# Transformer layer: normalisation, causal multi-head attention, and routed plus shared expert feed-forward

A Trainium2 kernel in raw Bass, and a series of changes to it. Each change is traced through the code, then its result is given.

The kernel loops over 16 heads in pairs, and each head passes through 20 slots, one for each group of a 512-column query block and a pair of key tiles. In a slot the Tensor engine forms scores for one group and the probability-value product for the group three slots back, Scalar takes the exponentials, and Vector or Pool subtracts to get the low parts of split operands. Background tasks in the same slots prepare the next head (projections, row maxima and the shift row) and transpose and project the output of finished query blocks, all through a two-bank PSUM ring. Each engine runs its own program, and semaphores such as `bg_ready`, `bg_drained`, `qk_hi_ready` and `attn_ready` order them by count. A second phase normalises again, computes router weights and runs the shared and routed experts over the same buffers.

## The inputs

The reference program's inputs, by name, type and shape:

~~~text
L0_attn_x: float32 [1, 2048, 128]
L0_attn_qkv_w: float32 [128, 16, 192]
L0_attn_qkv_b: float32 [16, 192]
L0_attn_out_w: float32 [16, 64, 128]
L0_attn_out_b: float32 [128]
L0_ffn_gate_w: float32 [8, 128]
L0_ffn_expert_gate: float32 [8, 352, 128]
L0_ffn_expert_up: float32 [8, 352, 128]
L0_ffn_expert_down: float32 [8, 128, 352]
L0_ffn_shared_gate: float32 [352, 128]
L0_ffn_shared_up: float32 [352, 128]
L0_ffn_shared_down: float32 [128, 352]
~~~

## The kernel

This version passes the check below. Parts that the changes do not touch are left out, as marked.

~~~python
from contextlib import ExitStack
import concourse.bass as bass
from concourse import mybir
F32, F32R = mybir.dt.float32, mybir.dt.float32r
F16, BF16, U32 = mybir.dt.float16, mybir.dt.bfloat16, mybir.dt.uint32
ALU, ACT = mybir.AluOpType, mybir.ActivationFunctionType
AX_X = mybir.AxisListType.X
P = 128
T = 2048
BLK = 512
NB = T // BLK
NT = T // P
H, D = 16, 64
PAIRS = H // 2
VW = 2 * D + 1
GROUPS = [(b, p) for b in range(NB) for p in range(2 * (b + 1))]
NG = len(GROUPS)
PRING, STRING, BGRING = 4, 2, 2
LAG = 3
EPS = 1e-5
NEG = -1.0e30
P_SCALE_LN = 2.772588722239781
F, FC = 352, 3
EXPERTS = 8
SHARED = EXPERTS
STEPS = NB * FC
HRING = 4
FLAG = 3
V_SLOTS = (5, 7, 9, 11)
MAX_FROM, MAX_TO, SHIFT_SLOT = 2, 18, 18
def ends_block(n):
    b, p = GROUPS[n]
    return p == 2 * b + 1
def spread(units, tasks):
    order, done = [], 0
    for k, unit in enumerate(units):
        order.append(unit)
        upto = -(-len(tasks) * (k + 1) // len(units))
        order += tasks[done:upto]
        done = upto
    return order
SUB_ON_DVE = (0, 2, 4, 7, 10, 13, 17)
def sub_on_pool(n):
    return n not in SUB_ON_DVE
def background(s, first, last):
    slots = [[] for _ in range(NG)]
    if not (last and s == 1):
        for k in range(4):
            slots[k].append(("qk", k))
            slots[V_SLOTS[k]].append(("v", k))
        chunks = [("max", t, c) for t in range(NT) for c in range((t + 4) // 4)]
        share = [0.6 if ends_block(n) else 1.0 for n in range(MAX_FROM, MAX_TO)]
        room, n = 0.0, MAX_FROM - 1
        for task in chunks:
            while room < 0.5:
                n += 1
                room += len(chunks) * share[n - MAX_FROM] / sum(share)
            slots[n].append(task)
            room -= 1.0
        slots[SHIFT_SLOT].append(("shift",))
    if s == 0 and not first:
        slots[4].append(("att_t", 3))
        slots[7].append(("att_y", 3))
    if s == 1:
        for b, n in ((0, 6), (1, 10), (2, 16)):
            slots[n].append(("att_t", b))
            slots[n + 3].append(("att_y", b))
    return slots
def count(slots):
    return sum(map(len, slots))
PROLOGUE = sum((s for s in background(1, False, False)), [])
PROLOGUE = [t for t in PROLOGUE if not t[0].startswith("att")]
N_FIRST = count(background(0, True, False)) + count(background(1, True, False))
N_LOOP = count(background(0, False, False)) + count(background(1, False, False))
N_LAST = count(background(0, False, True)) + count(background(1, False, True))
TAIL = [("att_t", 3), ("att_y", 3)]
BG_TOTAL = len(PROLOGUE) + N_FIRST + N_LOOP * (PAIRS - 2) + N_LAST + len(TAIL)
assert N_LOOP % BGRING == 0
def bg_base(i, first):
    return len(PROLOGUE) if first else (i - 1) * N_LOOP + (len(PROLOGUE) + N_FIRST)
def bg_bank(k_static):
    return k_static % BGRING
def wait(eng, sem, value):
    if not isinstance(value, int) or value > 0:
        eng.wait_ge(sem, value)
def layer_kernel(nc, x_t, qkv_w, qk_bias_in, v_bias, out_w, out_bias, gate_w_t, ffn_w, out_t):
    ctx = ExitStack()
    with ctx:
        def sb(name, shape, dtype):
            return ctx.enter_context(nc.sbuf_tensor(name, shape, dtype))
        def psum(name, shape, dtype):
            return ctx.enter_context(nc.psum_tensor(name, shape, dtype))
        def sem(name):
            return ctx.enter_context(nc.semaphore(name))
# ... lines 95 to 160 left out
        comb_dram = nc.dram_tensor("comb_dram", [EXPERTS, T], F32, kind="Internal").ap()
# ... lines 162 to 176 left out
        res_ready = sem("res_ready")
        st_ready, exp_done = sem("st_ready"), sem("exp_done")
        lo_dve, lo_pool = sem("lo_dve"), sem("lo_pool")
        p_used, rden_ready, pv_drained, attn_ready = sem("p_used"), sem("rden_ready"), sem("pv_drained"), sem("attn_ready")
        evac_self = sem("evac_self")
        bg_ready, bg_drained = sem("bg_ready"), sem("bg_drained")
        qk_hi_ready, k_dup_landed = sem("qk_hi_ready"), sem("k_dup_landed")
        q_dup_landed = [sem(f"q_dup_landed{b}") for b in range(NB)]
        q_lo_ready, k_lo_ready = sem("q_lo_ready"), sem("k_lo_ready")
        v_hi_ready, v_lo_ready = sem("v_hi_ready"), sem("v_lo_ready")
        neg_max_ready, shift_landed = sem("neg_max_ready"), sem("shift_landed")
        att_hi_ready, att_lo_ready = sem("att_hi_ready"), sem("att_lo_ready")
        logits_ready, router_max, router, router_exp, comb_ready = sem("logits_ready"), sem("router_max"), sem("router"), sem("router_exp"), sem("comb_ready")
        comb_t_ready, comb_t_copied, comb_stored = sem("comb_t_ready"), sem("comb_t_copied"), sem("comb_stored")
        e_landed = [sem(f"e_landed{s}") for s in range(2)]
        w_tok_landed, xw_ready, xw_hi_ready, xw_lo_ready = sem("w_tok_landed"), sem("xw_ready"), sem("xw_hi_ready"), sem("xw_lo_ready")
# ... lines 193 to 196 left out
        N_CONST = 12
        pool_per_head = sum(sub_on_pool(n) for n in range(NG))
        dve_per_head = NG - pool_per_head
        def lo_sem(G_head, n):
            if sub_on_pool(n):
                return lo_pool, G_head * pool_per_head + sum(sub_on_pool(k) for k in range(n + 1))
            return lo_dve, G_head * dve_per_head + sum(not sub_on_pool(k) for k in range(n + 1))
        def columns(n):
            b, p = GROUPS[n]
            return (256 if p == 2 * b + 1 else 0), BLK
        def blk(b):
            return slice(b * BLK, (b + 1) * BLK)
        def tile(t):
            return slice(t * P, (t + 1) * P)
        def max_width(t, c):
            return min(BLK, P * (t + 1) - BLK * c)
        def v_quad(slot, q, lo, hi):
            return v_parts[slot][:, 4 * q:4 * q + 4, lo:hi]
        def pairs(eng, body):
            body(0, True, False)
            with eng.Fori(1, PAIRS - 1) as i:
                body(i, False, False)
            body(PAIRS - 1, False, True)
        def passes(eng, body):
            body(0, 1, True, False)
            with eng.Fori(0, 3) as j:
                body(j * 2 + 1, 0, False, False)
                body(j * 2 + 2, 1, False, False)
            body(7, 0, False, False)
            body(8, 1, False, True)
        block = ctx.enter_context(nc.Block())
        @block.sync
        def _(sp):
            for b in range(NB):
                sp.dma_start(res[:, blk(b)], x_t[:, blk(b)]).then_inc(x_landed, 16)
            sp.dma_start(obias[:], out_bias).then_inc(small_landed, 16)
            sp.dma_start(gate_w[:], gate_w_t).then_inc(small_landed, 16)
            def head_weights(h, s):
                hs = bass.ds(h, 1)
                sp.dma_start(w_raw[s][:], qkv_w[:, hs, :].rearrange("e h d -> e (h d)")).then_inc(head_w_landed[s], 16)
                sp.dma_start(qk_bias[s][:], qk_bias_in[hs, :, :].rearrange("o p c -> (o p) c")).then_inc(head_w_landed[s], 16)
                sp.dma_start(vb[s][:], v_bias[hs, :].broadcast_to([P, D])).then_inc(head_w_landed[s], 16)
            def dup_and_shift(h, s, shift_count):
                for b in range(NB):
                    sp.wait_ge(qk_hi_ready, h * NB + b + 1)
                    sp.dma_start(q_hihi[s][D:P, blk(b)].bitcast(F32), q_hihi[s][0:D, blk(b)].bitcast(F32)
                                 ).then_inc(q_dup_landed[b], 16)
                sp.dma_start(k_hi_one[s][0:D, :].bitcast(F32), k_lohi[s][D:P, :].bitcast(F32)).then_inc(k_dup_landed, 16)
                sp.wait_ge(bg_drained, shift_count)
                sp.dma_start(q_lo_shift[s][D:D + 1, :].bitcast(F32),
                             shift_row[:, :].bitcast(F32)).then_inc(shift_landed, 16)
            head_weights(0, 0)
            head_weights(1, 1)
            dup_and_shift(0, 0, len(PROLOGUE))
            def body(i, first, last):
                base = bg_base(i, first)
                for s in range(2):
                    h = i * 2 + s
                    tasks = sum(background(s, first, last), [])
                    sp.wait_ge(st_ready, h * NG + 1)
                    if s == 0:
                        wait(sp, wo_lo_ready, i)
                        sp.dma_start(wo_raw[:], out_w[bass.ds(i * P, P), :]).then_inc(wo_landed, 16)
                    if not last:
                        head_weights(h + 2, s)
                    if not (last and s == 1):
                        dup_and_shift(h + 1, 1 - s, base + tasks.index(("shift",)) + 1)
                    base = base + len(tasks)
            pairs(sp, body)
            def expert_weights(p, s, expert):
                sp.dma_start(e_raw[s][:], ffn_w[bass.ds(expert, 1), :, :].rearrange("o p w -> (o p) w")
                             ).then_inc(e_landed[s], 16)
            expert_weights(0, 1, SHARED)
            expert_weights(1, 0, 0)
            sp.wait_ge(comb_t_copied, 4)
            sp.dma_start(comb_dram, comb_t).then_inc(comb_stored, 16)
            sp.wait_ge(comb_stored, 16)
            def body(p, s, first, last):
                if last:
                    return
                if not first:
                    sp.wait_ge(xw_ready, p * NB)
                sp.dma_start(w_tok[:], comb_dram[bass.ds(p, 1), :].broadcast_to([P, T])
                             ).then_inc(w_tok_landed, 16)
                if isinstance(p, int) and p >= 7:
                    return
                sp.wait_ge(e_hi_ready, p + 1)
                sp.wait_ge(e_lo_ready, p + 1)
                expert_weights(p + 2, s, p + 1)
            passes(sp, body)
            for b in range(NB):
                done = (out_copied_act, out_copied_dve)[b % 2]
                sp.wait_ge(done, b // 2 + 1)
                sp.dma_start(out_t[:, blk(b)], xn[:, blk(b)]).then_inc(out_stored, 16)
            sp.wait_ge(out_stored, 16 * NB)
        @block.gpsimd
        def _(pool):
# ... lines 294 to 313 left out
            def v_low(h, s, q):
                pool.wait_ge(v_hi_ready, h * 4 + q + 1)
                nc.gpsimd.tensor_tensor(v_quad(s, q, D + 1, VW), v32[:, q % 2], v_quad(s, q, 0, D),
                                        ALU.subtract).then_inc(v_lo_ready, 1)
            def background_task(task, k, h, s, pair):
                if task[0] == "qk":
                    b = task[1]
                    pool.wait_ge(qk_hi_ready, h * NB + b + 1)
                    nc.gpsimd.tensor_tensor(q_lo_shift[s][0:D, blk(b)], qk32[0:D, b % 2], q_hihi[s][0:D, blk(b)],
                                            ALU.subtract).then_inc(q_lo_ready, 1)
                elif task[0] == "v":
                    v_low(h, s, task[1])
                elif task[0] == "att_t":
                    pool.wait_ge(att_hi_ready, pair * NB + task[1] + 1)
                    nc.gpsimd.tensor_tensor(att_lo[:], att32[:], att_hi[:], ALU.subtract).then_inc(att_lo_ready, 1)
            for task in PROLOGUE:
                background_task(task, None, 0, 0, None)
            def p_low(h, n):
                G = h * NG + n
                lo, hi = columns(n)
                pool.wait_ge(exp_done, G + 1)
                ring = n % PRING
                a = prob[:, ring].rearrange("p (k c) -> p k c", k=2)[:, :, lo:hi]
                b = p_hi[:, ring].rearrange("p (k c) -> p k c", k=2)[:, :, lo:hi]
                o = p_lo[:, ring].rearrange("p (k c) -> p k c", k=2)[:, :, lo:hi]
                nc.gpsimd.tensor_tensor(o, a, b, ALU.subtract).then_inc(lo_pool, 1)
            def normalise(h, s, n):
                b = GROUPS[n][0]
                B = h * NB + b
                pool.wait_ge(rden_ready, B + 1)
                nc.gpsimd.tensor_tensor(pv_sum[:], pv32[:, :, 0:D], pv32[:, :, D + 1:VW], ALU.add
                                        ).then_inc(evac_self, 1)
                pool.wait_ge(evac_self, B + 1)
                nc.gpsimd.tensor_tensor(attn[:, 4 * b:4 * b + 4, s * D:(s + 1) * D], pv_sum[:],
                                        rden[:].broadcast_to([P, 4, D]), ALU.mult).then_inc(attn_ready, 1)
            def body(i, first, last):
                for s in range(2):
                    h = i * 2 + s
                    slots = background(s, first, last)
                    for n in range(NG):
                        m = (n - LAG - 1) % NG
                        if ends_block(m) and not (first and s == 0 and m > n):
                            normalise(h if m < n else h - 1, s if m < n else 1 - s, m)
                        for task in slots[n]:
                            if task[0] != "att_t":
                                background_task(task, None, h + 1, 1 - s, i if s else i - 1)
                        if sub_on_pool(n):
                            p_low(h, n)
                        for task in slots[n - 1] if n else []:
                            if task[0] == "att_t":
                                background_task(task, None, h + 1, 1 - s, i if s else i - 1)
            pairs(pool, body)
            normalise(H - 1, 1, NG - 1)
            background_task(TAIL[0], None, None, None, PAIRS - 1)
        @block.scalar
        def _(act):
            def layer_norm(turn):
                for b in range(NB):
                    act.wait_ge(ln_centered, turn * NB + b + 1)
                    nc.scalar.activation(sq[:, blk(b)], xn[:, blk(b)], ACT.Square).then_inc(ln_sq, 1)
                for b in range(NB):
                    act.wait_ge(ln_var, turn * NB + b + 1)
                    nc.scalar.activation(std[:, blk(b)], y_bank[b], ACT.Sqrt, bias=eps[:]).then_inc(ln_std, 1)
                for b in range(NB):
                    act.wait_ge(xn_ready, turn * NB + b + 1)
                    nc.scalar.copy(xn_hi[:, blk(b)], xn[:, blk(b)]).then_inc(xn_hi_ready, 1)
            def split_head_weights(h, s, landed):
                act.wait_ge(head_w_landed[s], landed)
                nc.scalar.copy(w_hi[s][:], w_raw[s][:, 0:2 * D]).then_inc(w_hi_ready, 1)
            def background_task(task, k, bank, h, s):
                if task[0] == "qk":
                    b = task[1]
                    act.wait_ge(bg_drained, k + 1)
                    nc.scalar.copy(q_hihi[s][0:D, blk(b)], qk32[0:D, b % 2])
                    nc.scalar.copy(k_lohi[s][D:P, blk(b)], qk32[D:P, b % 2]).then_inc(qk_hi_ready, 1)
                elif task[0] == "v":
                    q = task[1]
                    act.wait_ge(bg_drained, k + 1)
                    nc.scalar.copy(v_quad(s, q, 0, D), v32[:, q % 2]).then_inc(v_hi_ready, 1)
                elif task[0] == "att_t":
                    act.wait_ge(bg_drained, k + 1)
                    nc.scalar.copy(att_hi[:], att32[:]).then_inc(att_hi_ready, 1)
            def exps(h, n):
                G = h * NG + n
                lo, hi = columns(n)
                act.wait_ge(st_ready, G + 1)
                wait(act, p_used, G - PRING + 1)
                src = st[:, n % STRING, :, lo:hi]
                o32 = prob[:, n % PRING].rearrange("p (k c) -> p k c", k=2)[:, :, lo:hi]
                o16 = p_hi[:, n % PRING].rearrange("p (k c) -> p k c", k=2)[:, :, lo:hi]
                nc.scalar.activation(o32, src, ACT.Exp, bias=p_bias[:], scale=D ** -0.5)
                nc.scalar.activation(o16, src, ACT.Exp, bias=p_bias[:], scale=D ** -0.5).then_inc(exp_done, 1)
            act.wait_ge(consts, N_CONST)
            layer_norm(0)
            split_head_weights(0, 0, 48)
            split_head_weights(1, 1, 48)
            for k, task in enumerate(PROLOGUE):
                background_task(task, k, bg_bank(k), 0, 0)
            def body(i, first, last):
                base, at = bg_base(i, first), bg_base(0 if first else 1, first)
                late = None
                for s in range(2):
                    h = i * 2 + s
                    slots = background(s, first, last)
                    for n in range(NG):
                        exps(h, n)
                        for task in slots[n]:
                            if task[0] == "att_t":
                                late = (task, base, bg_bank(at), h + 1, 1 - s)
                            else:
                                background_task(task, base, bg_bank(at), h + 1, 1 - s)
                            base, at = base + 1, at + 1
                        if late and not any(t[0] == "att_t" for t in slots[n]):
                            background_task(*late)
                            late = None
                        if n == 10 and not last:
                            split_head_weights(h + 2, s, (i + 2) * 48)
                        if n == 10 and s == 0:
                            act.wait_ge(wo_landed, i * 16 + 16)
                            wait(act, bg_drained, base)
                            nc.scalar.copy(wo_hi[:], wo_raw[:]).then_inc(wo_hi_ready, 1)
            pairs(act, body)
            k = BG_TOTAL - 2
            background_task(TAIL[0], k, bg_bank(k), None, None)
            layer_norm(1)
            act.wait_ge(router, 1)
            nc.scalar.activation(pr[:], lg[:], ACT.Exp).then_inc(router_exp, 1)
            for b in range(NB):
                act.wait_ge(comb_t_ready, 1)
                nc.scalar.copy(comb_t[:, blk(b)], mean_bank[b][0:EXPERTS, :]).then_inc(comb_t_copied, 1)
            def expert_hi(p, s, landed):
                act.wait_ge(e_landed[s], landed)
                nc.scalar.copy(e_hi[s][:, 0:3 * FC * P], e_raw[s][:]).then_inc(e_hi_ready, 1)
            def hidden_hi(Q, q):
                act.wait_ge(h_ready, Q + 1)
                wait(act, down_done, Q - HRING + 1)
                nc.scalar.copy(h_hi[:, q % HRING], h32[q % HRING]).then_inc(h_hi_ready, 1)
            expert_hi(0, 1, 16)
            def body(p, s, first, last):
                for q in range(STEPS):
                    Q = p * STEPS + q
                    act.wait_ge(gu_ready, Q + 1)
                    nc.scalar.activation(silu[q % HRING], st[:, q % 2, 0, :], ACT.Silu).then_inc(silu_done, 1)
                    if not (first and q == 0):
                        hidden_hi(Q - 1, (q - 1) % STEPS)
                    if last:
                        continue
                    if q == 2:
                        wait(act, down_done, p * STEPS)
                        expert_hi(p + 1, 1 - s, e_count(p, s))
                    if 3 <= q < 3 + NB:
                        b = q - 3
                        act.wait_ge(xw_ready, p * NB + b + 1)
                        nc.scalar.copy(xw_hi[1 - s][:, blk(b)], xw32[:, b % 2]).then_inc(xw_hi_ready, 1)
            def e_count(p, s):
                return (p + 1) * 8 + 16 if s == 0 else (p + 2) * 8
            passes(act, body)
            hidden_hi(9 * STEPS - 1, STEPS - 1)
            for b in (0, 2):
                act.wait_ge(down_done, 8 * STEPS + FC * (b + 1))
                nc.scalar.copy(xn[:, blk(b)], y_bank[b]).then_inc(out_copied_act, 1)
        @block.vector
        def _(dve):
            def layer_norm(turn):
# ... lines 478 to 481 left out
                for b in range(NB):
                    dve.wait_ge(ln_std, turn * NB + b + 1)
                    nc.vector.reciprocal(std[:, blk(b)], std[:, blk(b)]).then_inc(ln_rstd, 1)
                    dve.wait_ge(ln_rstd, turn * NB + b + 1)
                    nc.vector.tensor_tensor(xn[:, blk(b)], xn[:, blk(b)], std[:, blk(b)], ALU.mult
# ... lines 487 to 491 left out
            def split_head_weights(h, s):
                dve.wait_ge(w_hi_ready, h + 1)
                nc.vector.tensor_tensor(w_lo[s][:], w_raw[s][:, 0:2 * D], w_hi[s][:], ALU.subtract
                                        ).then_inc(w_lo_ready, 1)
            def background_task(task, k, bank, h, s, maxes, att):
                dve.wait_ge(bg_ready, k + 1)
                if task[0] == "qk":
                    b = task[1]
                    wait(dve, q_lo_ready, h * NB + b - 1)
                    wait(dve, k_lo_ready, h * NB + b - 1)
                    nc.vector.tensor_scalar(qk32[:, b % 2], bg[:, bank], qk_bias[s][:, 0:1], None, ALU.add
                                            ).then_inc(bg_drained, 1)
                elif task[0] == "v":
                    q = task[1]
                    wait(dve, v_lo_ready, h * 4 + q - 1)
                    nc.vector.tensor_tensor(v32[:, q % 2], bg[:, bank].rearrange("p (r c) -> p r c", r=4)[:, :, D:P],
                                            vb[s][:].unsqueeze(1).broadcast_to([P, 4, D]), ALU.add
                                            ).then_inc(bg_drained, 1)
                elif task[0] == "max":
                    t, c = task[1:]
                    nc.vector.tensor_reduce(row_max[:, t, c:c + 1], bg[:, bank, 0:max_width(t, c)], AX_X,
                                            ALU.max).then_inc(bg_drained, 1)
                    if (t, c) == (NT - 1, NB - 1):
                        dve.wait_ge(bg_drained, k + 1)
                        nc.vector.tensor_reduce(neg_max[:], row_max[:], AX_X, ALU.max, negate=True
                                                ).then_inc(neg_max_ready, 1)
                elif task[0] == "shift":
                    wait(dve, shift_landed, h * 16)
                    nc.vector.tensor_copy(shift_row[:], bg[0:NT, bank, 0:P]).then_inc(bg_drained, 1)
                elif task[0] == "att_t":
                    wait(dve, att_lo_ready, att * NB + task[1])
                    nc.vector.tensor_copy(att32[:], bg[:, bank]).then_inc(bg_drained, 1)
                elif task[0] == "att_y":
                    b = task[1]
                    nc.vector.tensor_tensor(res[:, blk(b)], res[:, blk(b)], bg[:, bank], ALU.add
                                            ).then_inc(bg_drained, 1)
            def p_low(h, n):
                G = h * NG + n
                lo, hi = columns(n)
                dve.wait_ge(exp_done, G + 1)
                ring = n % PRING
                a = prob[:, ring].rearrange("p (k c) -> p k c", k=2)[:, :, lo:hi]
                b = p_hi[:, ring].rearrange("p (k c) -> p k c", k=2)[:, :, lo:hi]
                o = p_lo[:, ring].rearrange("p (k c) -> p k c", k=2)[:, :, lo:hi]
                nc.vector.tensor_tensor(o, a, b, ALU.subtract).then_inc(lo_dve, 1)
            def key_low(h, s, b):
                dve.wait_ge(qk_hi_ready, h * NB + b + 1)
                nc.vector.tensor_tensor(k_lohi[s][0:D, blk(b)], qk32[D:P, b % 2], k_lohi[s][D:P, blk(b)],
                                        ALU.subtract).then_inc(k_lo_ready, 1)
            def after(h, s, task, queue):
                if queue:
                    key_low(h, s, queue.pop())
                if task[0] == "qk":
                    queue.append(task[1])
            def evacuate(h, n, s):
                b = GROUPS[n][0]
                B = h * NB + b
                wait(dve, attn_ready, B)
                dve.wait_ge(p_used, h * NG + n + 1)
                nc.vector.tensor_copy(pv32[:].rearrange("p (a j) c -> p a j c", a=2), pv4).then_inc(pv_drained, 1)
                dve.wait_ge(pv_drained, B + 1)
                nc.vector.reciprocal(rden[:], pv32[:, :, D:D + 1]).then_inc(rden_ready, 1)
            for s in range(2):
                nc.vector.memset(k_hi_one[s][D:D + 1, :].bitcast(F32), 1.0).then_inc(consts, 1)
            dve.wait_ge(x_landed, 16 * NB)
            layer_norm(0)
            dve.wait_ge(small_landed, 32)
            dve.wait_ge(consts, N_CONST)
            nc.vector.tensor_scalar(res[:], res[:], obias[:, 0:1], None, ALU.add).then_inc(res_ready, 1)
            dve.wait_ge(res_ready, 1)
            split_head_weights(0, 0)
            split_head_weights(1, 1)
            queue = []
            for k, task in enumerate(PROLOGUE):
                background_task(task, k, bg_bank(k), 0, 0, None, None)
                after(0, 0, task, queue)
            def body(i, first, last):
                base, at = bg_base(i, first), bg_base(0 if first else 1, first)
                for s in range(2):
                    h = i * 2 + s
                    slots = background(s, first, last)
                    for n in range(NG):
                        m = (n - LAG - 1) % NG
                        if ends_block(m) and not (first and s == 0 and m > n):
                            evacuate(h if m < n else h - 1, m, s if m < n else 1 - s)
                        m = (n - 1) % NG
                        units = [None]
                        if not sub_on_pool(m) and not (first and s == 0 and n == 0):
                            units.append((p_low, h if n else h - 1, m))
                        for item in spread(units, slots[n]):
                            if item is None:
                                continue
                            if callable(item[0]):
                                item[0](*item[1:])
                                continue
                            background_task(item, base, bg_bank(at), h + 1, 1 - s, None, i if s else i - 1)
                            after(h + 1, 1 - s, item, queue)
                            base, at = base + 1, at + 1
                        if n == 10 and not last:
                            split_head_weights(h + 2, s)
                        if n == 10 and s == 0:
                            dve.wait_ge(wo_hi_ready, i + 1)
                            nc.vector.tensor_tensor(wo_lo[:], wo_raw[:], wo_hi[:], ALU.subtract
                                                    ).then_inc(wo_lo_ready, 1)
            pairs(dve, body)
            if not sub_on_pool(NG - 1):
                p_low(H - 1, NG - 1)
            evacuate(H - 1, NG - 1, 1)
            for k, task in zip((BG_TOTAL - 2, BG_TOTAL - 1), TAIL):
                background_task(task, k, bg_bank(k), None, None, None, PAIRS - 1)
            layer_norm(1)
            steps = [0]
            def own(ins):
                steps[0] += 1
                ins.then_inc(router, 1)
                dve.wait_ge(router, steps[0])
            dve.wait_ge(logits_ready, 1)
            logits = st[:, 0, 0, 0:NT * EXPERTS].rearrange("p (t e) -> p t e", e=EXPERTS)
            nc.vector.tensor_reduce(lg_max[:, :, 0], logits, AX_X, ALU.max).then_inc(router_max, 1)
            dve.wait_ge(router_max, 1)
            own(nc.vector.tensor_tensor(lg[:], logits, lg_max[:].broadcast_to([P, NT, EXPERTS]), ALU.subtract))
# ... lines 613 to 633 left out
            def expert_lo(p, s):
                dve.wait_ge(e_hi_ready, p + 1)
                nc.vector.tensor_tensor(e_lo[s][:, 0:3 * FC * P], e_raw[s][:], e_hi[s][:, 0:3 * FC * P],
                                        ALU.subtract).then_inc(e_lo_ready, 1)
            def hidden_lo(Q, q):
                dve.wait_ge(h_hi_ready, Q + 1)
                nc.vector.tensor_tensor(h_lo[:, q % HRING], h32[q % HRING], h_hi[:, q % HRING],
                                        ALU.subtract).then_inc(h_lo_ready, 1)
            def weighted_input(p, b):
                if b == 0:
                    dve.wait_ge(w_tok_landed, p * 16 + 16)
                wait(dve, xw_lo_ready, p * NB + b - 1)
                nc.vector.tensor_tensor(xw32[:, b % 2], xn[:, blk(b)], w_tok[:, blk(b)], ALU.mult
                                        ).then_inc(xw_ready, 1)
            def weighted_lo(p, s, b):
                dve.wait_ge(xw_hi_ready, p * NB + b + 1)
                nc.vector.tensor_tensor(xw_lo[s][:, blk(b)], xw32[:, b % 2], xw_hi[s][:, blk(b)], ALU.subtract
                                        ).then_inc(xw_lo_ready, 1)
            expert_lo(0, 1)
            def body(p, s, first, last):
                for q in range(STEPS):
                    Q = p * STEPS + q
                    dve.wait_ge(silu_done, Q + 1)
                    nc.vector.tensor_tensor(h32[q % HRING], silu[q % HRING], st[:, q % 2, 1, :], ALU.mult
                                            ).then_inc(h_ready, 1)
                    if not (first and q == 0):
                        hidden_lo(Q - 1, (q - 1) % STEPS)
                    if last:
                        continue
                    if q == 3:
                        expert_lo(p + 1, 1 - s)
                    if 4 <= q < 4 + NB:
                        weighted_lo(p, 1 - s, q - 4)
                    if 2 <= q < 2 + NB:
                        weighted_input(p, q - 2)
            passes(dve, body)
            hidden_lo(9 * STEPS - 1, STEPS - 1)
            for b in (1, 3):
                dve.wait_ge(down_done, 8 * STEPS + FC * (b + 1))
                nc.vector.tensor_copy(xn[:, blk(b)], y_bank[b]).then_inc(out_copied_dve, 1)
        @block.tensor
        def _(pe):
            def mm3(out, w_hi_ap, w_lo_ap, x_hi_ap, x_lo_ap, start, stop, skip=False):
                nc.tensor.matmul(out, w_hi_ap, x_hi_ap, start=start, stop=False, skip_group_check=skip)
                nc.tensor.matmul(out, w_hi_ap, x_lo_ap, start=False, stop=False, skip_group_check=skip)
                return nc.tensor.matmul(out, w_lo_ap, x_hi_ap, start=False, stop=stop, skip_group_check=skip)
            def layer_norm(turn):
                for b in range(NB):
                    if turn == 0:
                        pe.wait_ge(x_landed, 16 * NB)
                    nc.tensor.matmul(mean_bank[b], ones_mean[:], res[:, blk(b)], start=True, stop=True
                                     ).then_inc(ln_mean, 1)
                for b in range(NB):
                    pe.wait_ge(ln_sq, turn * NB + b + 1)
                    nc.tensor.matmul(y_bank[b], ones_mean[:], sq[:, blk(b)], start=True, stop=True
                                     ).then_inc(ln_var, 1)
            def background_task(task, k, bank, h, s, pair):
                wait(pe, bg_drained, k - BGRING + 1)
                if task[0] == "qk":
                    b = task[1]
                    if b == 0:
                        pe.wait_ge(w_lo_ready, h + 1)
                    mm3(bg[:, bank], w_hi[s][:], w_lo[s][:], xn_hi[:, blk(b)], xn_lo[:, blk(b)], True, True
                        ).then_inc(bg_ready, 1)
                elif task[0] == "v":
                    for r in range(4):
                        mm = nc.tensor.matmul(bg[:, bank, tile(r)], xn[:, tile(4 * task[1] + r)],
                                              w_raw[s][:, D:3 * D], start=True, stop=True)
                    mm.then_inc(bg_ready, 1)
                elif task[0] == "max":
                    t, c = task[1:]
                    if t % 4 == 0 and c == 0:
                        pe.wait_ge(q_dup_landed[t // 4], h * 16 + 16)
                        pe.wait_ge(k_lo_ready, h * NB + t // 4 + 1)
                    width = max_width(t, c)
                    wide = max(256, width)
                    diagonal = c == t // 4
                    mm = nc.tensor.matmul(bg[:, bank, 0:wide], q_hihi[s][:, tile(t)],
                                          k_lohi[s][:, c * BLK:c * BLK + wide], start=True, stop=not diagonal)
                    if diagonal:
                        mm = nc.tensor.matmul(bg[:, bank, width - P:width], ident_bf[:], mask_rows[:],
                                              start=False, stop=True)
                    mm.then_inc(bg_ready, 1)
                elif task[0] == "shift":
                    pe.wait_ge(neg_max_ready, h + 1)
                    nc.tensor.transpose(bg[0:NT, bank, 0:P], neg_max[:], ident[:]).then_inc(bg_ready, 1)
                elif task[0] == "att_t":
                    b = task[1]
                    pe.wait_ge(attn_ready, (pair * 2 + 1) * NB + b + 1)
                    for r in range(4):
                        mm = nc.tensor.transpose(bg[:, bank, tile(r)], attn[:, 4 * b + r, :], ident[:])
                    mm.then_inc(bg_ready, 1)
                elif task[0] == "att_y":
                    pe.wait_ge(wo_lo_ready, pair + 1)
                    pe.wait_ge(att_lo_ready, pair * NB + task[1] + 1)
                    mm3(bg[:, bank], wo_hi[:], wo_lo[:], att_hi[:], att_lo[:], True, True).then_inc(bg_ready, 1)
            def scores(h, s, n, k):
                G = h * NG + n
                b, p = GROUPS[n]
                lo, hi = columns(n)
                if k == 0:
                    wait(pe, exp_done, G - STRING + 1)
                if k == 0 and n == 0:
                    pe.wait_ge(shift_landed, h * 16 + 16)
                    pe.wait_ge(q_lo_ready, h * NB + NB)
                    pe.wait_ge(k_dup_landed, h * 16 + 16)
                kt = 2 * p + k
                out = st[:, n % STRING, k, lo:hi]
                q = slice(b * BLK + lo, b * BLK + hi)
                diagonal = kt >= 4 * b
                nc.tensor.matmul(out, k_lohi[s][:, tile(kt)], q_hihi[s][:, q], start=True, stop=False)
                mm = nc.tensor.matmul(out, k_hi_one[s][0:D + 1, tile(kt)], q_lo_shift[s][0:D + 1, q],
                                      start=False, stop=not diagonal)
                if diagonal:
                    j = kt - 4 * b
# ... lines 749 to 776 left out
            def body(i, first, last):
                base, at = bg_base(i, first), bg_base(0 if first else 1, first)
                for s in range(2):
                    h = i * 2 + s
                    slots = background(s, first, last)
                    for n in range(NG):
                        m = (n - LAG) % NG
                        units = [(scores, h, s, n, 0), (scores, h, s, n, 1)]
                        if m < n:
                            units += [(p_times_v, h, s, m, 0), (p_times_v, h, s, m, 1)]
                        elif not (first and s == 0):
                            units += [(p_times_v, h - 1, 1 - s, m, 0), (p_times_v, h - 1, 1 - s, m, 1)]
                        for item in spread(units, slots[n]):
                            if callable(item[0]):
                                item[0](*item[1:])
                                continue
                            background_task(item, base, bg_bank(at), h + 1, 1 - s, i if s else i - 1)
                            base, at = base + 1, at + 1
# ... lines 795 to 816 left out
            def down(Q, s, q, final):
                b, c = divmod(q, FC)
                d = slice((2 * FC + c) * P, (2 * FC + c + 1) * P)
                pe.wait_ge(h_lo_ready, Q + 1)
                mm3(y_bank[b], e_hi[s][:, d], e_lo[s][:, d], h_hi[:, q % HRING], h_lo[:, q % HRING],
                    False, final and c == FC - 1, skip=True).then_inc(down_done, 1)
            def body(p, s, first, last):
                pe.wait_ge(e_lo_ready, p + 1)
                for q in range(STEPS):
                    Q = p * STEPS + q
                    b, c = divmod(q, FC)
                    wait(pe, h_ready, Q - 1)
                    g = slice(c * P, (c + 1) * P)
                    u = slice((FC + c) * P, (FC + c + 1) * P)
                    if not first and c == 0:
                        pe.wait_ge(xw_lo_ready, (p - 1) * NB + b + 1)
                    up_hi, up_lo = (xn_hi, xn_lo) if first else (xw_hi[s], xw_lo[s])
                    mm3(st[:, q % 2, 0, :], e_hi[s][:, g], e_lo[s][:, g], xn_hi[:, blk(b)], xn_lo[:, blk(b)],
                        True, True)
                    mm3(st[:, q % 2, 1, :], e_hi[s][:, u], e_lo[s][:, u], up_hi[:, blk(b)], up_lo[:, blk(b)],
                        True, True).then_inc(gu_ready, 1)
                    m = (q - FLAG) % STEPS
                    if m < q:
                        down(Q - FLAG, s, m, last)
                    elif not first:
                        down(Q - FLAG, 1 - s, m, False)
# ... lines 843 to 845 left out
def kernel(L0_attn_x, L0_attn_qkv_w, L0_attn_qkv_b, L0_attn_out_w, L0_attn_out_b, L0_ffn_gate_w,
# ... lines 847 to 851 left out
    def rows(*parts):
        return np.concatenate([np.asarray(p) for p in parts], axis=0)
# ... lines 854 to 876 left out
    args = [nc.dram_tensor(n, a.shape, mybir.dt.from_np(a.dtype), kind="ExternalInput").ap()
            for n, a in arrays.items()]
    args.append(nc.dram_tensor("out_t", (P, T), F32, kind="ExternalOutput").ap())
# ... lines 880 to 883 left out
~~~

## The check

Each version is built for the chip and then run in the instruction-level simulator with its race detector on. The run must end, and the outputs must be finite and agree with the reference within bounds. A version can fail by a data race (a PSUM bank conflict among them), a semaphore race, a deadlock, NaN or inf, wrong values, a read of memory that it has not written, or a refusal by the build. The simulator fills memory that was never written with NaN and refuses most reads of bytes that still belong to an earlier tile.

## Change 1, to the kernel above

~~~diff
--- before.py
+++ after.py
@@ -26,8 +26,7 @@
 STEPS = NB * FC
 HRING = 4
 FLAG = 3
-V_SLOTS = (5, 7, 9, 11)
-MAX_FROM, MAX_TO, SHIFT_SLOT = 2, 18, 18
+MAX_FROM, MAX_TO, SHIFT_SLOT = 5, 18, 18
 def ends_block(n):
     b, p = GROUPS[n]
     return p == 2 * b + 1
@@ -39,7 +38,7 @@
         order += tasks[done:upto]
         done = upto
     return order
-SUB_ON_DVE = (0, 2, 4, 7, 10, 13, 17)
+SUB_ON_DVE = (0, 1, 2, 3, 4, 9, 13)
 def sub_on_pool(n):
     return n not in SUB_ON_DVE
 def background(s, first, last):
@@ -47,7 +46,7 @@
     if not (last and s == 1):
         for k in range(4):
             slots[k].append(("qk", k))
-            slots[V_SLOTS[k]].append(("v", k))
+            slots[k + 1].append(("v", k))
         chunks = [("max", t, c) for t in range(NT) for c in range((t + 4) // 4)]
         share = [0.6 if ends_block(n) else 1.0 for n in range(MAX_FROM, MAX_TO)]
         room, n = 0.0, MAX_FROM - 1
@@ -180,8 +179,7 @@
         p_used, rden_ready, pv_drained, attn_ready = sem("p_used"), sem("rden_ready"), sem("pv_drained"), sem("attn_ready")
         evac_self = sem("evac_self")
         bg_ready, bg_drained = sem("bg_ready"), sem("bg_drained")
-        qk_hi_ready, k_dup_landed = sem("qk_hi_ready"), sem("k_dup_landed")
-        q_dup_landed = [sem(f"q_dup_landed{b}") for b in range(NB)]
+        qk_hi_ready, qk_dup_landed = sem("qk_hi_ready"), sem("qk_dup_landed")
         q_lo_ready, k_lo_ready = sem("q_lo_ready"), sem("k_lo_ready")
         v_hi_ready, v_lo_ready = sem("v_hi_ready"), sem("v_lo_ready")
         neg_max_ready, shift_landed = sem("neg_max_ready"), sem("shift_landed")
@@ -237,11 +235,9 @@
                 sp.dma_start(qk_bias[s][:], qk_bias_in[hs, :, :].rearrange("o p c -> (o p) c")).then_inc(head_w_landed[s], 16)
                 sp.dma_start(vb[s][:], v_bias[hs, :].broadcast_to([P, D])).then_inc(head_w_landed[s], 16)
             def dup_and_shift(h, s, shift_count):
-                for b in range(NB):
-                    sp.wait_ge(qk_hi_ready, h * NB + b + 1)
-                    sp.dma_start(q_hihi[s][D:P, blk(b)].bitcast(F32), q_hihi[s][0:D, blk(b)].bitcast(F32)
-                                 ).then_inc(q_dup_landed[b], 16)
-                sp.dma_start(k_hi_one[s][0:D, :].bitcast(F32), k_lohi[s][D:P, :].bitcast(F32)).then_inc(k_dup_landed, 16)
+                sp.wait_ge(qk_hi_ready, h * NB + NB)
+                sp.dma_start(q_hihi[s][D:P, :].bitcast(F32), q_hihi[s][0:D, :].bitcast(F32)).then_inc(qk_dup_landed, 16)
+                sp.dma_start(k_hi_one[s][0:D, :].bitcast(F32), k_lohi[s][D:P, :].bitcast(F32)).then_inc(qk_dup_landed, 16)
                 sp.wait_ge(bg_drained, shift_count)
                 sp.dma_start(q_lo_shift[s][D:D + 1, :].bitcast(F32),
                              shift_row[:, :].bitcast(F32)).then_inc(shift_landed, 16)
@@ -702,9 +698,9 @@
                     mm.then_inc(bg_ready, 1)
                 elif task[0] == "max":
                     t, c = task[1:]
-                    if t % 4 == 0 and c == 0:
-                        pe.wait_ge(q_dup_landed[t // 4], h * 16 + 16)
-                        pe.wait_ge(k_lo_ready, h * NB + t // 4 + 1)
+                    if (t, c) == (0, 0):
+                        pe.wait_ge(qk_dup_landed, h * 32 + 32)
+                        pe.wait_ge(k_lo_ready, h * NB + NB)
                     width = max_width(t, c)
                     wide = max(256, width)
                     diagonal = c == t // 4
@@ -736,7 +732,6 @@
                 if k == 0 and n == 0:
                     pe.wait_ge(shift_landed, h * 16 + 16)
                     pe.wait_ge(q_lo_ready, h * NB + NB)
-                    pe.wait_ge(k_dup_landed, h * 16 + 16)
                 kt = 2 * p + k
                 out = st[:, n % STRING, k, lo:hi]
                 q = slice(b * BLK + lo, b * BLK + hi)
~~~

The change issues the `v` tasks in slots 1 to 4, starts `max` at slot 5, reassigns `SUB_ON_DVE`, and replaces the per-block duplicate semaphores with one `qk_dup_landed`. Two things are to be checked: whether each quad of `v_parts` is rewritten only after the earlier head's last `p_times_v` has read it, and whether `qk_dup_landed` at `h * 32 + 32` covers every read of both duplicates.

The Tensor engine issues `p_times_v` for group n - 3, so the earlier head's groups 17, 18 and 19 come in slots 0, 1 and 2. With p = 5, 6, 7 and `kt = 2 * p + k` they use key tiles 10 to 15. Tiles 0 to 7 were last used by groups 12 to 15, inside the earlier head itself. Task `v` q sits in slot q + 1: quad 2 in slot 3, quad 3 in slot 4. Scalar's copy into `v_quad` waits on `bg_drained`, which waits on the `bg_ready` of the task's own matmuls, issued after those `p_times_v`. The Trainium skill ("TensorE: Matmul & The Clock Gate") has matmuls complete in program order, so each quad's reads are over first.

Each head adds 16 + 16 to `qk_dup_landed`. After issuing a pair, SP waits for `bg_drained` to reach `shift_count`, a count that includes that head's `max` (0, 0). The next pair therefore cannot fill this head's 32. All `max` and `scores` reads of `q_hihi` and all `scores` reads of `k_hi_one` stand behind that one wait on the Tensor queue. The four `key_low` increments which that task also awaits are issued by slot 4, before slot 5.

Verdict: it passes the check.

Result: the version passed the check.

## Change 2, on top of change 1

~~~diff
--- before.py
+++ after.py
@@ -26,10 +26,7 @@
 STEPS = NB * FC
 HRING = 4
 FLAG = 3
-MAX_FROM, MAX_TO, SHIFT_SLOT = 5, 18, 18
-def ends_block(n):
-    b, p = GROUPS[n]
-    return p == 2 * b + 1
+MAX_SLOTS, SHIFT_SLOT = 18, 18
 def spread(units, tasks):
     order, done = [], 0
     for k, unit in enumerate(units):
@@ -38,32 +35,31 @@
         order += tasks[done:upto]
         done = upto
     return order
-SUB_ON_DVE = (0, 1, 2, 3, 4, 9, 13)
 def sub_on_pool(n):
-    return n not in SUB_ON_DVE
+    return n % 5 not in (1, 3)
 def background(s, first, last):
     slots = [[] for _ in range(NG)]
     if not (last and s == 1):
-        for k in range(4):
-            slots[k].append(("qk", k))
-            slots[k + 1].append(("v", k))
-        chunks = [("max", t, c) for t in range(NT) for c in range((t + 4) // 4)]
-        share = [0.6 if ends_block(n) else 1.0 for n in range(MAX_FROM, MAX_TO)]
-        room, n = 0.0, MAX_FROM - 1
-        for task in chunks:
-            while room < 0.5:
+        tasks = [("qk", b) for b in range(NB)] + [("v", q) for q in range(4)]
+        tasks += [("max", t, c) for t in range(NT) for c in range((t + 4) // 4)]
+        cost = {"qk": 1.2, "v": 0.8, "max": 0.6}
+        share = [0.55 if GROUPS[n][1] == 2 * GROUPS[n][0] + 1 else 1.0 for n in range(MAX_SLOTS)]
+        total = sum(cost[t[0]] for t in tasks)
+        room, n = 0.0, -1
+        for task in tasks:
+            while room < cost[task[0]] / 2:
                 n += 1
-                room += len(chunks) * share[n - MAX_FROM] / sum(share)
+                room += total * share[n] / sum(share)
             slots[n].append(task)
-            room -= 1.0
+            room -= cost[task[0]]
         slots[SHIFT_SLOT].append(("shift",))
     if s == 0 and not first:
-        slots[4].append(("att_t", 3))
-        slots[7].append(("att_y", 3))
+        slots[3].append(("att_t", 3))
+        slots[4].append(("att_y", 3))
     if s == 1:
         for b, n in ((0, 6), (1, 10), (2, 16)):
             slots[n].append(("att_t", b))
-            slots[n + 3].append(("att_y", b))
+            slots[n + 1].append(("att_y", b))
     return slots
 def count(slots):
     return sum(map(len, slots))
@@ -202,6 +198,9 @@
         def columns(n):
             b, p = GROUPS[n]
             return (256 if p == 2 * b + 1 else 0), BLK
+        def ends_block(n):
+            b, p = GROUPS[n]
+            return p == 2 * b + 1
         def blk(b):
             return slice(b * BLK, (b + 1) * BLK)
         def tile(t):
@@ -347,17 +346,13 @@
                     h = i * 2 + s
                     slots = background(s, first, last)
                     for n in range(NG):
+                        for task in slots[n]:
+                            background_task(task, None, h + 1, 1 - s, i if s else i - 1)
                         m = (n - LAG - 1) % NG
                         if ends_block(m) and not (first and s == 0 and m > n):
                             normalise(h if m < n else h - 1, s if m < n else 1 - s, m)
-                        for task in slots[n]:
-                            if task[0] != "att_t":
-                                background_task(task, None, h + 1, 1 - s, i if s else i - 1)
                         if sub_on_pool(n):
                             p_low(h, n)
-                        for task in slots[n - 1] if n else []:
-                            if task[0] == "att_t":
-                                background_task(task, None, h + 1, 1 - s, i if s else i - 1)
             pairs(pool, body)
             normalise(H - 1, 1, NG - 1)
             background_task(TAIL[0], None, None, None, PAIRS - 1)
@@ -407,21 +402,14 @@
                 background_task(task, k, bg_bank(k), 0, 0)
             def body(i, first, last):
                 base, at = bg_base(i, first), bg_base(0 if first else 1, first)
-                late = None
                 for s in range(2):
                     h = i * 2 + s
                     slots = background(s, first, last)
                     for n in range(NG):
                         exps(h, n)
                         for task in slots[n]:
-                            if task[0] == "att_t":
-                                late = (task, base, bg_bank(at), h + 1, 1 - s)
-                            else:
-                                background_task(task, base, bg_bank(at), h + 1, 1 - s)
+                            background_task(task, base, bg_bank(at), h + 1, 1 - s)
                             base, at = base + 1, at + 1
-                        if late and not any(t[0] == "att_t" for t in slots[n]):
-                            background_task(*late)
-                            late = None
                         if n == 10 and not last:
                             split_head_weights(h + 2, s, (i + 2) * 48)
                         if n == 10 and s == 0:
@@ -700,6 +688,7 @@
                     t, c = task[1:]
                     if (t, c) == (0, 0):
                         pe.wait_ge(qk_dup_landed, h * 32 + 32)
+                        pe.wait_ge(q_lo_ready, h * NB + NB)
                         pe.wait_ge(k_lo_ready, h * NB + NB)
                     width = max_width(t, c)
                     wide = max(256, width)
@@ -731,7 +720,6 @@
                     wait(pe, exp_done, G - STRING + 1)
                 if k == 0 and n == 0:
                     pe.wait_ge(shift_landed, h * 16 + 16)
-                    pe.wait_ge(q_lo_ready, h * NB + NB)
                 kt = 2 * p + k
                 out = st[:, n % STRING, k, lo:hi]
                 q = slice(b * BLK + lo, b * BLK + hi)
~~~

The change spreads background tasks by cost, brings `att_t` and `att_y` forward, runs Pool's tasks ahead of `normalise` in each slot, and moves a `q_lo_ready` wait. Two things are to be checked: whether `q_lo_ready` is still awaited before `scores` reads `q_lo_shift`, and whether every `attn_ready` count an `att_t` needs comes from a `normalise` that Pool reaches before waiting on that task's `att_hi_ready`.

`pe.wait_ge(q_lo_ready, h * NB + NB)` now stands in `max` (0, 0), issued while the preceding head runs. The head's `scores` follow on the same queue. Pool's four `qk` subtractions fall in slots 0 and 2 and that `max` in slot 4, so `q_lo_shift` stays covered.

`attn_ready` rises by one per `normalise`, four per head. `m = (n - LAG - 1) % NG` puts the `normalise` of group 19 in slot 3 of the next head. `att_t` 3 is in slot 3 too, and Pool's loop over `slots[n]` now runs before `normalise`.

Take i = 1, head 2. `attn_ready` is 7: four from head 0, three from head 1. In slot 3 Pool finishes `v` 0, 1 and 2, then waits for `att_hi_ready` 4, which stands at 3. Scalar's copy would add the fourth, but waits for that task's `bg_drained`. Vector, which would post it, waits for the task's `bg_ready`. Tensor, before its transposes, waits for `attn_ready` (0 * 2 + 1) * 4 + 3 + 1 = 8. The eighth increment is in the `normalise` queued behind Pool's own wait, so the circle is closed.

Verdict: it deadlocks.

Result: the version deadlocked.

~~~text
DeadlockException: Deadlock detected!
simulate(): machine quiescent with 15 timeline(s) still parked — deadlock:
  Core 0: ACT waits for DVE, DVE waits for PE, PE waits for PL, PL waits for ACT.
  The program has branches, so an instruction said to be still to come may never run.
  Core 0: ACT is stuck at I-1090 (TensorCopy, kernel.py:386): bg_drained (Sem132) is 160 and must be >= 161. DVE I-2578 (TensorScalarPtr, kernel.py:486) adds 1 on each pass of its loop, and DVE is stuck in that loop at I-8796; 164 more instructions would add to it.
  Core 0: DVE is stuck at I-8796 (FusedRegOps, just before kernel.py:507): bg_ready (Sem131) is 160 and must be >= 161. PE I-5264 (Matmult, kernel.py:663) adds 1 on each pass of its loop, and PE is stuck in that loop at I-5416; 164 more instructions would add to it.
  Co
~~~

## Change 3, on top of change 1

~~~diff
--- before.py
+++ after.py
@@ -26,10 +26,7 @@
 STEPS = NB * FC
 HRING = 4
 FLAG = 3
-MAX_FROM, MAX_TO, SHIFT_SLOT = 5, 18, 18
-def ends_block(n):
-    b, p = GROUPS[n]
-    return p == 2 * b + 1
+MAX_SLOTS, SHIFT_SLOT = 18, 18
 def spread(units, tasks):
     order, done = [], 0
     for k, unit in enumerate(units):
@@ -38,32 +35,31 @@
         order += tasks[done:upto]
         done = upto
     return order
-SUB_ON_DVE = (0, 1, 2, 3, 4, 9, 13)
 def sub_on_pool(n):
-    return n not in SUB_ON_DVE
+    return n % 5 not in (1, 3)
 def background(s, first, last):
     slots = [[] for _ in range(NG)]
     if not (last and s == 1):
-        for k in range(4):
-            slots[k].append(("qk", k))
-            slots[k + 1].append(("v", k))
-        chunks = [("max", t, c) for t in range(NT) for c in range((t + 4) // 4)]
-        share = [0.6 if ends_block(n) else 1.0 for n in range(MAX_FROM, MAX_TO)]
-        room, n = 0.0, MAX_FROM - 1
-        for task in chunks:
-            while room < 0.5:
+        tasks = [("qk", b) for b in range(NB)] + [("v", q) for q in range(4)]
+        tasks += [("max", t, c) for t in range(NT) for c in range((t + 4) // 4)]
+        cost = {"qk": 1.2, "v": 0.8, "max": 0.6}
+        share = [0.55 if GROUPS[n][1] == 2 * GROUPS[n][0] + 1 else 1.0 for n in range(MAX_SLOTS)]
+        total = sum(cost[t[0]] for t in tasks)
+        room, n = 0.0, -1
+        for task in tasks:
+            while room < cost[task[0]] / 2:
                 n += 1
-                room += len(chunks) * share[n - MAX_FROM] / sum(share)
+                room += total * share[n] / sum(share)
             slots[n].append(task)
-            room -= 1.0
+            room -= cost[task[0]]
         slots[SHIFT_SLOT].append(("shift",))
     if s == 0 and not first:
         slots[4].append(("att_t", 3))
-        slots[7].append(("att_y", 3))
+        slots[5].append(("att_y", 3))
     if s == 1:
         for b, n in ((0, 6), (1, 10), (2, 16)):
             slots[n].append(("att_t", b))
-            slots[n + 3].append(("att_y", b))
+            slots[n + 1].append(("att_y", b))
     return slots
 def count(slots):
     return sum(map(len, slots))
@@ -202,6 +198,9 @@
         def columns(n):
             b, p = GROUPS[n]
             return (256 if p == 2 * b + 1 else 0), BLK
+        def ends_block(n):
+            b, p = GROUPS[n]
+            return p == 2 * b + 1
         def blk(b):
             return slice(b * BLK, (b + 1) * BLK)
         def tile(t):
@@ -265,7 +264,7 @@
             expert_weights(0, 1, SHARED)
             expert_weights(1, 0, 0)
             sp.wait_ge(comb_t_copied, 4)
-            sp.dma_start(comb_dram, comb_t).then_inc(comb_stored, 16)
+            sp.dma_start(comb_dram, comb_t[:]).then_inc(comb_stored, 16)
             sp.wait_ge(comb_stored, 16)
             def body(p, s, first, last):
                 if last:
@@ -347,17 +346,13 @@
                     h = i * 2 + s
                     slots = background(s, first, last)
                     for n in range(NG):
+                        for task in slots[n]:
+                            background_task(task, None, h + 1, 1 - s, i if s else i - 1)
                         m = (n - LAG - 1) % NG
                         if ends_block(m) and not (first and s == 0 and m > n):
                             normalise(h if m < n else h - 1, s if m < n else 1 - s, m)
-                        for task in slots[n]:
-                            if task[0] != "att_t":
-                                background_task(task, None, h + 1, 1 - s, i if s else i - 1)
                         if sub_on_pool(n):
                             p_low(h, n)
-                        for task in slots[n - 1] if n else []:
-                            if task[0] == "att_t":
-                                background_task(task, None, h + 1, 1 - s, i if s else i - 1)
             pairs(pool, body)
             normalise(H - 1, 1, NG - 1)
             background_task(TAIL[0], None, None, None, PAIRS - 1)
@@ -407,21 +402,14 @@
                 background_task(task, k, bg_bank(k), 0, 0)
             def body(i, first, last):
                 base, at = bg_base(i, first), bg_base(0 if first else 1, first)
-                late = None
                 for s in range(2):
                     h = i * 2 + s
                     slots = background(s, first, last)
                     for n in range(NG):
                         exps(h, n)
                         for task in slots[n]:
-                            if task[0] == "att_t":
-                                late = (task, base, bg_bank(at), h + 1, 1 - s)
-                            else:
-                                background_task(task, base, bg_bank(at), h + 1, 1 - s)
+                            background_task(task, base, bg_bank(at), h + 1, 1 - s)
                             base, at = base + 1, at + 1
-                        if late and not any(t[0] == "att_t" for t in slots[n]):
-                            background_task(*late)
-                            late = None
                         if n == 10 and not last:
                             split_head_weights(h + 2, s, (i + 2) * 48)
                         if n == 10 and s == 0:
@@ -700,6 +688,7 @@
                     t, c = task[1:]
                     if (t, c) == (0, 0):
                         pe.wait_ge(qk_dup_landed, h * 32 + 32)
+                        pe.wait_ge(q_lo_ready, h * NB + NB)
                         pe.wait_ge(k_lo_ready, h * NB + NB)
                     width = max_width(t, c)
                     wide = max(256, width)
@@ -731,7 +720,6 @@
                     wait(pe, exp_done, G - STRING + 1)
                 if k == 0 and n == 0:
                     pe.wait_ge(shift_landed, h * 16 + 16)
-                    pe.wait_ge(q_lo_ready, h * NB + NB)
                 kt = 2 * p + k
                 out = st[:, n % STRING, k, lo:hi]
                 q = slice(b * BLK + lo, b * BLK + hi)
~~~

The change spreads background tasks by cost, runs Pool's tasks ahead of `normalise` in each slot, shortens the `att_t` to `att_y` gap, and stores `comb_t[:]`. Two things are to be checked: whether the `normalise` feeding each `att_t` precedes, in Pool's order, the slot where Pool waits on `att_hi_ready`, and whether each `v_parts` quad is rewritten only after the earlier head's `p_times_v` reads.

Pool runs the `normalise` of group m in slot m + 4: groups 1, 5 and 11 in slots 5, 9 and 15, and group 19 in slot 3 of the next head. `att_t` 0, 1 and 2 sit in slots 6, 10 and 16, and `att_t` 3 in slot 4 of the next head. Each is one slot behind its `normalise`, so running tasks first within a slot does not put Pool's `att_hi_ready` wait ahead of it. Vector's `evacuate`, which posts `rden_ready`, is first in the same-numbered slots 5, 9, 15 and 3. After the loop, `normalise(H - 1, 1, NG - 1)` precedes `TAIL[0]`.

The costs total 32 and the shares 16.65, giving 1.92 per full slot and 1.06 per block-ending slot. That places `qk` in slots 0 and 2, `v` 0 to 2 in slot 3 and `v` 3 in slot 4. The earlier head's last `p_times_v` groups, 17 to 19, are issued in slots 0 to 2. Matmuls complete in program order (the Trainium skill, "TensorE: Matmul & The Clock Gate"), and the copy into `v_quad` follows `bg_ready` through `bg_drained`. Every quad is free when rewritten.

Verdict: it passes the check.

Result: the version passed the check.

## Change 4, to the kernel above

~~~diff
--- before.py
+++ after.py
@@ -27,11 +27,13 @@
 HRING = 4
 FLAG = 3
 V_SLOTS = (5, 7, 9, 11)
-MAX_FROM, MAX_TO, SHIFT_SLOT = 2, 18, 18
+MAX_FROM, MAX_TO, SHIFT_SLOT = 3, 18, 18
 def ends_block(n):
     b, p = GROUPS[n]
     return p == 2 * b + 1
 def spread(units, tasks):
+    if not units:
+        return list(tasks)
     order, done = [], 0
     for k, unit in enumerate(units):
         order.append(unit)
@@ -355,12 +357,12 @@
                         if ends_block(m) and not (first and s == 0 and m > n):
                             normalise(h if m < n else h - 1, s if m < n else 1 - s, m)
                         for task in slots[n]:
-                            if task[0] != "att_t":
+                            if task[0] == "v":
                                 background_task(task, None, h + 1, 1 - s, i if s else i - 1)
                         if sub_on_pool(n):
                             p_low(h, n)
                         for task in slots[n - 1] if n else []:
-                            if task[0] == "att_t":
+                            if task[0] in ("att_t", "qk"):
                                 background_task(task, None, h + 1, 1 - s, i if s else i - 1)
             pairs(pool, body)
             normalise(H - 1, 1, NG - 1)
@@ -525,24 +527,20 @@
                     b = task[1]
                     nc.vector.tensor_tensor(res[:, blk(b)], res[:, blk(b)], bg[:, bank], ALU.add
                                             ).then_inc(bg_drained, 1)
-            def p_low(h, n):
-                G = h * NG + n
+            def p_low(h, n, k):
                 lo, hi = columns(n)
-                dve.wait_ge(exp_done, G + 1)
+                if k == 0:
+                    dve.wait_ge(exp_done, h * NG + n + 1)
+                cols = slice(k * BLK + lo, k * BLK + hi)
                 ring = n % PRING
-                a = prob[:, ring].rearrange("p (k c) -> p k c", k=2)[:, :, lo:hi]
-                b = p_hi[:, ring].rearrange("p (k c) -> p k c", k=2)[:, :, lo:hi]
-                o = p_lo[:, ring].rearrange("p (k c) -> p k c", k=2)[:, :, lo:hi]
-                nc.vector.tensor_tensor(o, a, b, ALU.subtract).then_inc(lo_dve, 1)
+                low = nc.vector.tensor_tensor(p_lo[:, ring, cols], prob[:, ring, cols], p_hi[:, ring, cols],
+                                              ALU.subtract)
+                if k == 1:
+                    low.then_inc(lo_dve, 1)
             def key_low(h, s, b):
                 dve.wait_ge(qk_hi_ready, h * NB + b + 1)
                 nc.vector.tensor_tensor(k_lohi[s][0:D, blk(b)], qk32[D:P, b % 2], k_lohi[s][D:P, blk(b)],
                                         ALU.subtract).then_inc(k_lo_ready, 1)
-            def after(h, s, task, queue):
-                if queue:
-                    key_low(h, s, queue.pop())
-                if task[0] == "qk":
-                    queue.append(task[1])
             def evacuate(h, n, s):
                 b = GROUPS[n][0]
                 B = h * NB + b
@@ -561,10 +559,10 @@
             dve.wait_ge(res_ready, 1)
             split_head_weights(0, 0)
             split_head_weights(1, 1)
-            queue = []
             for k, task in enumerate(PROLOGUE):
                 background_task(task, k, bg_bank(k), 0, 0, None, None)
-                after(0, 0, task, queue)
+                if task[0] == "qk":
+                    key_low(0, 0, task[1])
             def body(i, first, last):
                 base, at = bg_base(i, first), bg_base(0 if first else 1, first)
                 for s in range(2):
@@ -575,18 +573,18 @@
                         if ends_block(m) and not (first and s == 0 and m > n):
                             evacuate(h if m < n else h - 1, m, s if m < n else 1 - s)
                         m = (n - 1) % NG
-                        units = [None]
+                        units = []
                         if not sub_on_pool(m) and not (first and s == 0 and n == 0):
-                            units.append((p_low, h if n else h - 1, m))
+                            units = [(p_low, h if n else h - 1, m, k) for k in range(2)]
                         for item in spread(units, slots[n]):
-                            if item is None:
-                                continue
                             if callable(item[0]):
                                 item[0](*item[1:])
                                 continue
                             background_task(item, base, bg_bank(at), h + 1, 1 - s, None, i if s else i - 1)
-                            after(h + 1, 1 - s, item, queue)
                             base, at = base + 1, at + 1
+                        for task in slots[n - 1] if n else []:
+                            if task[0] == "qk":
+                                key_low(h + 1, 1 - s, task[1])
                         if n == 10 and not last:
                             split_head_weights(h + 2, s)
                         if n == 10 and s == 0:
@@ -594,8 +592,8 @@
                             nc.vector.tensor_tensor(wo_lo[:], wo_raw[:], wo_hi[:], ALU.subtract
                                                     ).then_inc(wo_lo_ready, 1)
             pairs(dve, body)
-            if not sub_on_pool(NG - 1):
-                p_low(H - 1, NG - 1)
+            for k in range(0 if sub_on_pool(NG - 1) else 2):
+                p_low(H - 1, NG - 1, k)
             evacuate(H - 1, NG - 1, 1)
             for k, task in zip((BG_TOTAL - 2, BG_TOTAL - 1), TAIL):
                 background_task(task, k, bg_bank(k), None, None, None, PAIRS - 1)
~~~

The change halves the Vector engine's `p_low`, runs `key_low` and Pool's `qk` subtraction one slot after their `qk` task, and starts `max` at slot 3. Two things are to be checked: whether the single `lo_dve` increment on the second half covers both halves of `p_lo`, and whether the delayed `q_lo_ready` and `k_lo_ready` increments can always arrive before the tasks awaiting them block their producers.

`cols` spans `k * BLK + lo` to `k * BLK + hi`, so k = 0 and 1 together name the columns of the former `[:, :, lo:hi]` view. `exp_done` at G + 1 covers both halves, as `exps` writes both. Only k = 1 increments `lo_dve`, leaving one count per group and seven per head, as `lo_sem` expects. The halves run in order on one queue. The Trainium skill ("PSUM — Partial Sum Buffer") has Vector's queue as strict FIFO and an engine-attached increment as firing on completion, so the second half's increment comes after the first half has gone through the same pipeline; `exps` already relies on such an order on Scalar, with one increment on its second activation.

`qk` b is in slot b; Pool's subtraction and `key_low` for it now come late in slot b + 1, needing Scalar's `qk_hi_ready` from slot b. Vector's `qk` b waits for b - 1 increments of this head, the last from block b - 2, placed in slot b - 1 on both engines. On Tensor, `max` with t = 0, 4, 8 and 12 first occurs in slots 3, 4, 7 and 12, while `key_low` 0 to 3 run in slots 1 to 4. `scores` needs all four `q_lo_ready` only in the next head. Each of these waits looks back to an earlier slot, so they form no circle.

Verdict: it passes the check.

Result: the version passed the check.
